# A change to a kernel

A Trainium2 kernel in raw Bass. Each change is traced through the code before it is run; then its result is given, and at the end why.

## The inputs

From the reference program:

~~~python
kernel_name = 'mk_recurrent_d2_jaxref_r4_1934f0'
~~~

The reference program's inputs, by name, type and shape:

~~~text
L0_attn_x: float32 [8, 512, 256]
L0_attn_w_qkv: float32 [768, 256]
L0_attn_w_out: float32 [256, 256]
L0_ffn_w_gate: int32 [768, 256]
L0_ffn_w_up: int32 [768, 256]
L0_ffn_w_down: int32 [256, 768]
L1_attn_in_proj_w: float32 [256, 768]
L1_attn_in_proj_b: float32 [768]
L1_attn_short_w: float32 [256, 1, 3]
L1_attn_short_b: float32 [256]
L1_attn_fw1: float32 [1, 64]
L1_attn_fb1: float32 [64]
L1_attn_fw2: float32 [64, 128]
L1_attn_fb2: float32 [128]
L1_attn_fw3: float32 [128, 512]
L1_attn_fb3: float32 [512]
L1_attn_out_w: float32 [256, 256]
L1_attn_out_b: float32 [256]
L1_ffn_wg1: float32 [256, 64]
L1_ffn_bg1: float32 [64]
L1_ffn_wg2: float32 [64, 40]
L1_ffn_bg2: float32 [40]
L1_ffn_We: float32 [20, 256, 256]
L1_ffn_be: float32 [20, 256]
~~~

## The kernel

This version passes the check below. Parts that the changes do not touch are left out, as marked.

~~~python
import math
import numpy as np
import concourse.bass as bass
from concourse import mybir
from contextlib import ExitStack
F32 = mybir.dt.float32
F32R = mybir.dt.float32r
F16 = mybir.dt.float16
I32 = mybir.dt.int32
U32 = mybir.dt.uint32
ALU = mybir.AluOpType
ACT = mybir.ActivationFunctionType
AX = mybir.AxisListType
P = 128
B, T, C = 8, 512, 256
NT = T // P
CC = C // P
NH, HD = 16, 16
NG, GH = 4, 4
SCALE = 1.0 / math.sqrt(HD)
FF = 768
NF = FF // P
# ... lines 23 to 25 left out
KS = 96
# ... lines 27 to 33 left out
HI, LO = 0, 1
EARLY = 3
FIRST_HALF = 3
ZW = 448
M0 = 64
PAIRS = ((HI, HI), (HI, LO), (LO, HI))
Q_PARTS, K_PARTS = zip(*PAIRS)
def at_least(eng, sem, value):
    if isinstance(value, int) and value <= 0:
        return
    eng.wait_ge(sem, value)
def program(nc, x, wqkvT, woutT, wguT, wdT, wg1, bg1, wg2, bg2, winT, bin_, short, wo2, bo2, fw1, fb1, fw2, fb2,
# ... lines 46 to 52 left out
    with ctx:
        sem = lambda name: ctx.enter_context(nc.semaphore(name))
# ... lines 55 to 76 left out
        nothing = keep("nothing", [P, C])
# ... lines 78 to 91 left out
        before = keep("before", [P, P], F16)
# ... lines 93 to 96 left out
        Wqkv = keep("Wqkv", [P, 2, CC, 3 * C], F32R)
# ... lines 98 to 104 left out
        Wd = keep("Wd", [P, NF, C], F32R)
        xnT_at = cursor[0]
        xnT = keep("xnT", [P, 2, CC, T], F32R)
        qs_at = cursor[0]
        qs = keep("qs", [KS, NH, T], F32R)
        ks = keep("ks", [KS, NH, T], F32R)
        V_at = cursor[0]
        V = keep("V", [P, NT, NH, 2 * HD])
# ... lines 113 to 141 left out
        Mneg = keep("Mneg", [P, 1, NT, GH])
        Mhi = keep("Mhi", [P, NT, GH], F32R)
        Mparts = keep("Mparts", [P, 2, GH, NT])
        mv = keep("mv", [P, NT, 2])
        veps = keep("veps", [P, NT])
        rstd = keep("rstd", [P, NT])
        early_at = cursor[0]
        mrow = keep("mrow", [2 * GH * NT, P])
        stats = keep("stats", [P, NT, 6])
        wes_at = cursor[0]
        (PT,), e1 = share(("PT", [P, 2, GH, 1280], F32))
        (sil, h32, h), e2 = share(("sil", [P, 2, T], F32), ("h32", [P, 2, T], F32), ("h", [P, NF, 2, T], F32R))
        assert 4 * T * (4 + 2 * FIRST_HALF) <= 4 * GH * 1280
        (st_qkv, st_gu, st_d, st_g1), e3 = share(
            ("st_qkv", [P, CC, 3 * C], F32), ("st_gu", [P, CC, 2 * FF], I32),
            ("st_d", [P, NF, C], I32), ("st_g1", [P, CC, P], F32))
# ... lines 158 to 232 left out
        e_in = [sem(f"e_in{n}") for n in range(NE // EACH)]
        E_IN = 16 * (CC + 1)
        PS = ctx.enter_context(nc.psum_tensor("PS", [P, 8, T], F32))
        def f(ap):
            return ap.bitcast(F32)
# ... lines 238 to 245 left out
        U = {n: sem("u_" + n) for n in """xT_in win_in inv_in wo_in edges vx_ps vx_sb conv0 conv tr v2_hi v2_lo vf_ps vf_sb
            dstep look y_ps o_sb s_ps s_sb""".split()}
        m_in = sem("m_in"); r_pool = sem("r_pool"); r_dve = sem("r_dve"); r_ps = sem("r_ps"); r_tab = sem("r_tab")
        t_hi = sem("t_hi"); t_lo = sem("t_lo"); f_ps = sem("f_ps"); f_sb = sem("f_sb")
        f_hi = sem("f_hi"); f_lo = sem("f_lo"); h_sb = sem("h_sb"); h_first = sem("h_first"); f_cf = sem("f_cf"); h_fix = sem("h_fix")
# ... lines 251 to 346 left out
        def split_v_high(act, b):
            act.wait_ge(U["tr"], b + 1)
            at_least(act, U["vf_ps"], 4 * b)
            act.activation(v2[:, HI, :, :].rearrange("p (a t) c -> p a (t c)", a=2), PS[:, 4:6, :], ACT.Copy
                           ).then_inc(U["v2_hi"], 1)
        def transformed(act, b):
            for n in range(4):
# ... lines 354 to 356 left out
                act.activation(Vf[:, n // 2, 2 * (n % 2):2 * (n % 2) + 2, :].rearrange("p q c -> p (q c)"),
                               PS[:, n, :], ACT.Copy).then_inc(U["vf_sb"], 1)
# ... lines 359 to 373 left out
        def split_v_low(dve, b):
            dve.wait_ge(U["v2_hi"], b + 1)
            dve.tensor_tensor(v2[:, LO, :, :].rearrange("p (a t) c -> p a (t c)", a=2), PS[:, 4:6, :],
                              f(v2[:, HI, :, :]).rearrange("p (a t) c -> p a (t c)", a=2), ALU.subtract
# ... lines 378 to 446 left out
        def gated(dve, b):
            for m in range(CC):
                dve.wait_ge(U["y_ps"], 2 * b + m + 1)
                if m == 0:
                    dve.wait_ge(U["vx_sb"], 4 * (b + 1))
                dve.tensor_tensor(o32[:, m, :], PS[:, 6 + m, :], x2_of(b, m), ALU.mult).then_inc(U["o_sb"], 1)
        def branch_out(dve, b, halves=range(2)):
            for n in halves:
                dve.wait_ge(U["s_ps"], 2 * b + n + 1)
                if n == 0:
                    dve.wait_ge(U["o_sb"], 2 * (b + 1))
                dve.tensor_tensor(s2[:, bass.ds(NT * b + 2 * n, 2), :],
                                  PS[:, 4 + n, :].rearrange("p (t c) -> p t c", t=2),
                                  bo2b[:, :].unsqueeze(1).to_broadcast([P, 2, C]), ALU.add
                                  ).then_inc(U["s_sb"], 1)
        def next_rows_T(act, b):
            act.dma_start(f(xT[:, :, :, :]), xn2T_parts[b]).then_inc(U["xT_in"], 16)
        def pe_turn(pe, b):
            last = b == B - 1
            if not last:
                project(pe, b + 1)
            back_first(pe, b)
            if not last:
                transposes(pe, b + 1)
            if last:
                back_second_halves(pe, b)
            else:
                back_second(pe, b)
# ... lines 475 to 481 stand in the diff
        names = """x_in ln_var ln_std ln_done tx xnT_hi xnT_lo qk_ps qk_hi qk_lo v_ps v_sb
            gu_ps silu_sb h32_sb h_hi h_lo h_lo_last down_ps g_sb ln2_var ln2_std ln2_done cnt counted counts_in ranked sent t2 xn2T_hi xn2T_lo hg_ps hg_sb
            lg_ps lg_in lge_sb x1_out xn2T_out xres_in unit maxed m_parts mt mrow_sb m_in st_ps
            exped masked pv ot_sb otr rinv_sb on_sb ont ont_0 ont_1 op y_sb x1_sb step spare_clear x1_half"""
        S = {n: sem("s_" + n) for n in names.split()}
        UNITS = ((3, (0, 1), 512), (3, (2, 3), 512), (2, (0, 1), 384), (2, (2, 3), 384),
                 (1, (0, 1, 2, 3), 256), (0, (0, 1, 2, 3), 128))
        NU = len(UNITS)
        BANK = (2, 0, 4, 6, 4, 6)
        PIECES = (((0, 0, 0),), ((1, 0, 512), (3, 384, 896)), ((2, 0, 1024),))
        WIDTH = (512, 512, 256)
        COL = {0: 0, 1: 512, 2: 1024, 3: 896}
        def slot_of(g, u):
            if g == 0:
                return 2 if u % 2 == 0 else 4
            return 2 * (((NU + 1) * g + u + 1) % 2)
        def scores_of_unit(slot, u):
            qt, heads, keys = UNITS[u]
            if keys > 256:
                return [PS[:, slot + n, 0:keys] for n in range(2)], PS[:, slot:slot + 2, 0:keys]
            if keys == 256:
                both = PS[:, slot:slot + 2, :].rearrange("p a (b k) -> p (a b) k", b=2)
                return [PS[:, slot + n // 2, 256 * (n % 2):256 * (n % 2) + 256] for n in range(4)], both
            return ([PS[:, slot, 128 * n:128 * n + 128] for n in range(4)],
                    PS[:, slot, :].rearrange("p (a k) -> p a k", a=4))
        S["mhi"] = sem("s_mhi")
        S["stack_in"] = [sem(f"s_stack_in{g}") for g in range(NG)]
        S["spilt"] = [sem(f"s_spilt{m}") for m in range(2)]
# ... lines 510 to 513 left out
        def route_step(dve, b, n, ins, wait=True):
# ... lines 515 to 517 left out
        def ranks(dve, b, bank, part):
            if part == 0:
                dve.wait_ge(S["counted"], b + 1)
                within = PS[:, bank, 0:NE * NT].rearrange("p (t e) -> p t e", t=NT)
                route_step(dve, b, 12, dve.tensor_tensor(
                    rank[:, :, :], within, next_row[:, :].unsqueeze(1).to_broadcast([P, NT, NE]), ALU.add))
# ... lines 524 to 542 left out
        def attention_sync(sp):
            def load_x(b):
                at_least(sp, S["ln_done"], NT * b)
                sp.dma_start(xin[:, :, :], x[b].rearrange("(t p) d -> p t d", p=P)).then_inc(S["x_in"], 16)
            def spill(b, pieces=range(4)):
# ... lines 548 to 550 left out
                for m, (src, n) in [(m, ((qhl, 0), (khl, 1))[m % 2]) for m in pieces]:
                    sp.wait_ge(S["qk_lo"], 4 * b + m + 1)
                    sp.dma_start(qk_parts[n, m // 2], f(src[:, m // 2, :, :])).then_inc(S["spilt"][m // 2], 16)
            def stack(b, g):
# ... lines 555 to 559 left out
                sp.dma_start(f(qs[M0:M0 + 2, GH * g:GH * g + GH, :]),
                             nothing[0:2, :].unsqueeze(1).to_broadcast([2, GH * T // C, C])
                             ).then_inc(S["stack_in"][g], 16)
                for n, (dst, parts) in enumerate(((qs, Q_PARTS), (ks, K_PARTS))):
                    for blk, part in enumerate(parts):
                        sp.dma_start(
                            f(dst[HD * blk:HD * blk + HD, GH * g:GH * g + GH, :]),
# ... lines 567 to 577 left out
            def rows_of_maxima(b, g):
                sp.wait_ge(S["mrow_sb"], NG * b + g + 1)
                sp.dma_start(f(qs[M0:M0 + 2, GH * g:GH * g + GH, :]), mrow[:, :]).then_inc(S["m_in"], 16)
            def clear_spare():
                sp.dma_start(slots_in.rearrange("(e r) d -> r e d", r=CAP)[0:P, :, :],
                             nothing[:, :].unsqueeze(1).to_broadcast([P, NE, C])).then_inc(S["spare_clear"], 16)
            def load_filter():
                sp.wait_ge(S["qk_ps"], 4 * B)
# ... lines 586 to 614 left out
                    if g < NG:
                        rows_of_maxima(b, g)
                    if g == 0 and not last:
                        spill(b + 1, range(4) if first else (3,))
                    if g == 0 and first:
                        load_x(b + 2)
                        load_res(b)
                    if g > 0 and not last:
                        stack(b + 1, g - 1)
                if first:
                    clear_spare()
            def load_weights():
                sp.dma_start(st_qkv[:, :, :], wqkvT.rearrange("(c p) n -> p c n", p=P)).then_inc(qkv_in, 16)
                sp.dma_start(ident[:, :], ident_c).then_inc(ident_in, 16)
                sp.dma_start(st_gu[:, :, :], wguT.rearrange("(c p) n -> p c n", p=P)).then_inc(gu_in, 16)
                sp.dma_start(st_d[:, :, :], wdT.rearrange("(c p) n -> p c n", p=P)).then_inc(d_in, 16)
                sp.dma_start(st_g1[:, :, :], wg1.rearrange("(c p) n -> p c n", p=P)).then_inc(g1_in, 16)
                sp.dma_start(Wout[:, :, :], woutT.rearrange("(c p) n -> p c n", p=P)).then_inc(rest_in, 16)
                sp.dma_start(Wg2[:, :], wg2).then_inc(rest_in, 16)
                sp.dma_start(bg1c[:, :], bg1).then_inc(rest_in, 16)
                sp.dma_start(bg2b[:, :], bg2.partition_broadcast(P)).then_inc(rest_in, 16)
                sp.dma_start(ramp[:, :], ramp_c.partition_broadcast(P)).then_inc(rest_in, 16)
                sp.dma_start(tile_col[:, :], ramp_c.rearrange("o p -> p o")).then_inc(rest_in, 16)
            load_x(0)
            load_weights()
# ... lines 640 to 647 stand in the diff
                sequence(b)
            sequence(B - 2, ahead=False)
            sp.wait_ge(S["xn2T_out"], 16 * (B - 2))
            sequence(B - 1, last=True, ahead=False)
            sp.wait_ge(S["xn2T_out"], 16 * (B - 1))
            load_convolution()
            sp.wait_ge(S["pv"], NG * B)
            load_experts(sp, 0)
            sp.wait_ge(e_in[0], 16)
            load_experts(sp, 1)
            sp.wait_ge(e_in[0], 32)
            store(B - 1)
            load_experts(sp, 2)
            sp.wait_ge(e_in[1], 16)
            load_experts(sp, 3)
            store_T(B - 1)
            sp.wait_ge(S["x1_out"], 16 * B)
            sp.wait_ge(S["ln2_done"], NT * B)
            load_biases(sp, 0)
            for n in range(4, EARLY_PIECES):
                sp.wait_ge(e_in[(n - 1) // CC], 16 * ((n - 1) % CC + 1))
                load_experts(sp, n)
            load_biases(sp, 1)
            sp.wait_ge(S["xn2T_out"], 16 * B)
            sp.wait_ge(S["spare_clear"], 16)
            sp.wait_ge(U["wo_in"], 16)
        def attention_tensor(pe):
            def split_products(out, lhs, rhs, chunks=CC, pairs=PAIRS):
                n, last = len(pairs) * chunks, None
                for c in range(chunks):
                    for i, j in pairs:
                        n -= 1
                        last = pe.matmul(out, lhs(i, c), rhs(j, c), start=last is None, stop=n == 0)
                return last
            def transposed_x(b):
                pe.wait_ge(S["ln_done"], NT * (b + 1))
                if not (isinstance(b, int) and b == 0):
                    pe.wait_ge(S["h32_sb"], NF * b - 1)
                for c in range(CC):
                    for t in range(NT):
                        last = pe.transpose(PS[:, 4 + c, P * t:P * t + P], xn[:, t, P * c:P * c + P], ident[:, :])
                last.then_inc(S["tx"], 1)
            def project_qk(b, tiles):
                for m in tiles:
                    if m == 0:
                        pe.wait_ge(S["xnT_hi"], b + 1)
                        pe.wait_ge(S["xnT_lo"], b + 1)
                        at_least(pe, S["g_sb"], 2 * b)
                    if m >= 2:
                        pe.wait_ge(S["qk_lo"], 4 * b + m - 1)
                    o = C * (m % 2) + P * (m // 2)
# ... lines 699 to 704 stand in the diff
                        at_least(pe, S["exped"], 48 * b)
                    if t == 2:
                        at_least(pe, S["ot_sb"], NG * b)
                    last = split_products(PS[:, 6 + t // 2, C * (t % 2):C * (t % 2) + C],
                                          lambda i, c: xnT[:, i, c, P * t:P * t + P],
                                          lambda j, c: Wqkv[:, j, c, 2 * C:3 * C])
                    if t % 2:
                        last.then_inc(S["v_ps"], 1)
            def gate_up(b, tiles, halves=range(2)):
                for i in tiles:
                    bank = BANK[i]
                    gate_first = halves[0] == 0
                    if not gate_first:
                        assert i < 2
                    elif i == 0:
                        at_least(pe, S["maxed"], NU * NG * b)
                        pe.wait_ge(S["xnT_hi"], b + 1)
                        pe.wait_ge(S["xnT_lo"], b + 1)
                    elif i == 1:
                        at_least(pe, S["mrow_sb"], NG * b)
                        if isinstance(b, int) and b == 0:
                            pe.wait_ge(S["qk_lo"], 4)
                    elif i == 2:
                        at_least(pe, S["exped"], 48 * b)
# ... lines 729 to 732 left out
                    for half in halves:
                        o = FF * half + P * i
                        last = split_products(PS[:, bank + half, :],
                                              lambda i_, c: Wgu[:, c, o:o + P],
                                              lambda j, c: xnT[:, j, c, :], pairs=((HI, HI), (HI, LO)))
                        last.then_inc(S["gu_ps"], 1)
            def down(b, first):
                at_least(pe, S["ont_0"], b)
                at_least(pe, S["ont_1"], b)
                if isinstance(b, int) and b == 0:
                    pe.wait_ge(S["qk_lo"], 4)
                for n in range(2):
                    if n == 1 and not first:
                        route_transposes(b - 1)
                    for i in range(NF):
# ... lines 748 to 753 left out
                        for t in (2 * n, 2 * n + 1):
                            for part in (HI, LO):
                                ins = pe.matmul(PS[:, n, C * (t % 2):C * (t % 2) + C],
                                                h[:, i, part, P * t:P * t + P], Wd[:, i, :],
                                                start=i == 0 and part == HI and t % 2 == 0,
                                                stop=i == NF - 1 and part == LO and t % 2 == 1,
# ... lines 760 to 812 left out
            def unit(b, g, u):
# ... lines 814 to 818 left out
                elif g == 0 and u == 1:
                    pe.wait_ge(S["xnT_lo"], up_to(b + 2))
                    pe.wait_ge(S["h32_sb"], NF * (b + 1))
                elif g == 1 and u == 0:
                    pe.wait_ge(S["qk_lo"], 4 * up_to(b + 2))
# ... lines 824 to 835 left out
                for n, (j, out) in enumerate(zip(heads, places)):
                    hd = GH * g + j
                    pe.matmul(out, qs[:, hd, P * qt:P * qt + P], ks[:, hd, 0:keys], start=n % a_bank == 0,
                              stop=False, skip_group_check=True)
                for n in range(len(heads) // a_bank):
                    diagonal = PS[:, slot + n, 0:keys * a_bank].rearrange("p (a k) -> p a k", a=a_bank)
                    last = pe.matmul(diagonal[:, :, keys - P:keys], ident16[:, :],
                                     mask16[:, :].unsqueeze(1).to_broadcast([P, a_bank, P]),
                                     start=False, stop=True, skip_group_check=True)
                last.then_inc(S["unit"], 1)
            def maxima_as_rows(b, g):
                slot = slot_of(g, NU)
                pe.wait_ge(S["m_parts"], NG * b + g + 1)
                pe.matmul(PS[0:2 * GH * NT, slot, 0:P], Mparts[:, :, :, :].rearrange("p r j t -> p (r j t)"),
                          ident[:, :], start=True, stop=True).then_inc(S["mt"], 1)
            def transposed_scores(b, g, j):
                hd = GH * g + j
                if hd == 0:
                    pe.wait_ge(S["xnT_lo"], up_to(b + 2))
# ... lines 855 to 857 left out
                for n, piece in enumerate(PIECES):
                    if hd > 0:
                        pe.wait_ge(S["exped"], 48 * b + 3 * (hd - 1) + n + 1)
                    for kt, col, _ in piece:
                        last = pe.matmul(PS[:, 4 + n, col:col + T - P * kt], ks[:, hd, P * kt:P * kt + P],
                                         qs[:, hd, P * kt:T], start=True, stop=True)
                    last.then_inc(S["st_ps"], 1)
            def values(b, g, tiles):
# ... lines 866 to 871 left out
                for kt in tiles:
                    for j in range(GH):
                        last = pe.matmul(PS[32 * j:32 * j + 32, 7, P * kt:T], V[:, kt, GH * g + j, :],
# ... lines 875 to 941 left out
            def sequence(b, first=False, last=False):
                gate_up(b, range(EARLY, NF))
                if not last:
                    transposed_x(b + 1)
                if first:
                    pe.wait_ge(d_sb, 1)
                down(b, first)
                if first:
                    pe.wait_ge(w_ms, 3)
# ... lines 951 to 955 left out
                for u in range(2, NU):
                    if not last and u < NU - 1:
                        project_qk(b + 1, (u - 2,))
# ... lines 959 to 961 left out
                if not last:
                    project_qk(b + 1, (3,))
                else:
                    filter_step(2)
                if not first:
                    route_hidden(b - 1, b + 1, 0)
                maxima_as_rows(b, 0)
                if not first:
                    route_hidden(b - 1, b + 1, 1)
                attention(b, first, last)
                heads_as_rows(b, last)
                if not last:
                    project_v(b + 1, (2, 3))
                else:
                    filter_spectrum(0, 1)
                output_transposes(b)
                if not last:
                    gate_up(b + 1, (2,))
                if first:
                    pe.wait_ge(rest_in, REST)
                    pe.wait_ge(g1_lo, 1)
                project_out(b)
                if last:
                    filter_spectrum(1, 0)
# ... lines 986 to 993 stand in the diff
            gate_up(0, (2,))
            sequence(0, first=True)
            with pe.Fori(1, B - 1) as b:
                sequence(b)
            sequence(B - 1, last=True)
            pe.wait_ge(t_lo, 2)
            pe.wait_ge(h_sb, 1)
            project(pe, 0, (0, 1))
            route_transposes(B - 1)
            project(pe, 0, (2,))
            for c in range(CC):
                route_hidden(B - 1, B, c)
            route_logits(B - 1)
            project(pe, 0, (3,))
            transposes(pe, 0)
            counts(B - 1, 3)
            pe.wait_ge(S["counts_in"], B)
            forward(pe, 0)
            pe.wait_ge(r_pool, 1)
            pe.wait_ge(r_dve, PLAN_STEPS)
            for n in range(2):
                last = pe.matmul(PS[:, 4, 128 * n:128 * n + NBLK], ones[:, :], spread[:, n, :], start=True, stop=True)
            last.then_inc(r_ps, 1)
        def attention_scalar(act):
            def split_x(b):
                act.wait_ge(S["tx"], b + 1)
                at_least(act, S["gu_ps"], 2 * NF * b)
                act.activation(xnT[:, HI, :, :], PS[:, 4:6, :], ACT.Copy).then_inc(S["xnT_hi"], 1)
            def split_qk(b):
                for m in range(4):
                    if m == 0:
                        at_least(act, S["on_sb"], NT * (b - 1))
                        at_least(act, S["ont"], b - 1)
                    act.wait_ge(S["qk_ps"], 4 * b + m + 1)
                    dst = khl if m % 2 else qhl
                    act.activation(dst[:, m // 2, HI, :], PS[:, m % 2, :], ACT.Copy).then_inc(S["qk_hi"], 1)
            def keep_v(b):
                for n in range(2):
                    act.wait_ge(S["v_ps"], 2 * b + n + 1)
                    if n == 0:
                        at_least(act, S["pv"], NG * b)
                    act.activation(V[:, 2 * n:2 * n + 2, :, 0:HD].rearrange("p t h d -> p (t h) d"),
                                   PS[:, 6 + n, :].rearrange("p (x d) -> p x d", d=HD), ACT.Copy
                                   ).then_inc(S["v_sb"], 1)
            def silu_of_gate(b, i):
                act.wait_ge(S["gu_ps"], 2 * NF * b + 2 * i + 1)
                if i == 0:
                    at_least(act, S["pv"], NG * b - 1)
                if i == FIRST_HALF:
                    at_least(act, S["pv"], NG * b)
                if i >= 2:
                    act.wait_ge(S["h32_sb"], NF * b + i - 1)
                act.activation(sil[:, i % 2, :], PS[:, BANK[i], :], ACT.Silu, scale=QSCALE
                               ).then_inc(S["silu_sb"], 1)
            def hidden(b, i):
                act.wait_ge(S["h32_sb"], NF * b + i + 1)
                if i == 0:
                    at_least(act, S["down_ps"], 2 * b)
                act.activation(h[:, i, HI, :], h32[:, i % 2, :], ACT.Copy).then_inc(S["h_hi"], 1)
# ... lines 1053 to 1063 left out
            def split_x1(b):
                act.wait_ge(S["t2"], b + 1)
                act.wait_ge(S["op"], 2 * (b + 1))
                act.activation(xn2T[:, HI, :, :], PS[:, 2:4, :], ACT.Copy).then_inc(S["xn2T_hi"], 1)
# ... lines 1068 to 1073 left out
            def exps(b, g, j):
# ... lines 1075 to 1079 left out
                hd = GH * g + j
# ... lines 1081 to 1084 left out
            def keep_heads(b, g):
# ... lines 1086 to 1089 left out
                act.activation(OT[:, g, :], PS[:, 7, :], ACT.Copy).then_inc(S["ot_sb"], 1)
            def attention(b, first, last):
                for s in range(1, NG + 2):
# ... lines 1093 to 1096 left out
                    if s == NG + 1 and not last:
                        silu_of_gate(b + 1, 0)
                        silu_of_gate(b + 1, 1)
                    if s <= NG:
                        for j in range(GH):
# ... lines 1102 to 1109 left out
            def filter_high():
                act.wait_ge(f_cf, 1)
                act.activation(v2[:, HI, :, :], Zf[:, :, :], ACT.Copy).then_inc(f_hi, 1)
            def spectrum_imaginary(half):
                act.wait_ge(f_ps, 5 + 2 * half)
                act.activation(HB[:, half, :, :].rearrange("p a c -> p (a c)"), PS[:, SPECTRUM_BANK[half, 1], :],
                               ACT.Copy).then_inc(h_sb, 1)
            def spectrum_real(half):
                act.wait_ge(f_ps, 4 + 2 * half)
                for dst in (HA, HN):
                    act.activation(dst[:, half, :, :].rearrange("p a c -> p (a c)"),
                                   PS[:, SPECTRUM_BANK[half, 0], :], ACT.Copy).then_inc(h_sb, 1)
            def split_output(b):
# ... lines 1123 to 1125 left out
                act.activation(OnT[:, 0, :], PS[:, 0, :], ACT.Copy).then_inc(S["ont_0"], 1)
            def sequence(b, first=False, last=False):
                for i in range(EARLY, NF):
                    silu_of_gate(b, i)
                    hidden(b, i)
                gate_of_output(b, first, last)
                if last:
                    act.wait_ge(m_in, 16 * 8)
                    act.activation(Fwd[:, HI, :, :], st_f[:, :, :], ACT.Copy).then_inc(t_hi, 1)
                if last:
                    filter_hidden()
                if not last:
                    split_qk(b + 1)
                if not first:
                    route_hidden(b - 1)
                if last:
                    filter_high()
                attention(b, first, last)
                if not last:
                    hidden(b + 1, 0)
                    hidden(b + 1, 1)
                    keep_v(b + 1)
                if last:
                    act.wait_ge(U["win_in"], 16 * 3)
                    act.activation(Win[:, HI, :, :], st_win[:, :, :], ACT.Copy).then_inc(t_hi, 1)
                    spectrum_imaginary(0)
                split_output(b)
# ... lines 1153 to 1178 stand in the diff
            sequence(B - 1, last=True)
            spectrum_real(1)
            spectrum_imaginary(1)
            projected(act, 0, (0, 1))
            first_tap(act, 0)
            act.activation(idle_a[:, :], neghalf[:, 0:1], ACT.Gelu)
            split_x1(B - 1)
            projected(act, 0, (2,))
            route_hidden(B - 1)
            route_exps(B - 1)
            projected(act, 0, (3,))
            split_v_high(act, 0)
            transformed(act, 0)
        def attention_vector(dve):
            NORM_X = (xin, stats, mv, veps, rstd, xn, "ln_var", "ln_std", "ln_done")
            NORM_X1 = (xres, stats2, mv2, veps2, rstd2, xn2, "ln2_var", "ln2_std", "ln2_done")
            def norm_stats(b, norm):
                src, st, _, _, _, _, var_sem, _, _ = norm
                if norm is NORM_X:
                    dve.wait_ge(S["x_in"], 16 * (b + 1))
                else:
                    dve.wait_ge(S["x1_sb"], b + 1)
                for t in range(NT):
                    last = dve.bn_stats(st[:, t, :], src[:, t, :])
                last.then_inc(S[var_sem], 1)
# ... lines 1204 to 1224 left out
            def split_x(b):
                dve.wait_ge(S["xnT_hi"], b + 1)
                dve.tensor_tensor(xnT[:, LO, :, :], PS[:, 4:6, :], f(xnT[:, HI, :, :]), ALU.subtract
                                  ).then_inc(S["xnT_lo"], 1)
            def split_qk(b, tiles):
                for m in tiles:
                    dve.wait_ge(S["qk_hi"], 4 * b + m + 1)
                    dst = khl if m % 2 else qhl
                    dve.tensor_tensor(dst[:, m // 2, LO, :], PS[:, m % 2, :], f(dst[:, m // 2, HI, :]),
                                      ALU.subtract).then_inc(S["qk_lo"], 1)
            def gated(b, i):
                dve.wait_ge(S["gu_ps"], 2 * NF * b + 2 * i + 2)
                dve.wait_ge(S["silu_sb"], NF * b + i + 1)
                if i >= 2:
                    dve.wait_ge(S["h_hi"], NF * b + i - 1)
                    dve.wait_ge(S["h_lo"], (NF - 1) * b + i - 1)
                dve.scalar_tensor_tensor(out=h32[:, i % 2, :], in0=PS[:, BANK[i] + 1, :], scalar=QSCALE,
                                         in1=sil[:, i % 2, :], op0=ALU.mult, op1=ALU.mult
                                         ).then_inc(S["h32_sb"], 1)
            def last_hidden_low(b):
                dve.wait_ge(S["h_hi"], NF * (b + 1))
                dve.tensor_tensor(h[:, NF - 1, LO, :], h32[:, (NF - 1) % 2, :], f(h[:, NF - 1, HI, :]), ALU.subtract
                                  ).then_inc(S["h_lo_last"], 1)
            def route_logits(b):
                dve.wait_ge(S["lg_ps"], b + 1)
                logits = PS[:, 7, 0:P].rearrange("p (t e) -> p t e", t=NT)[:, :, 0:NE]
                route_step(dve, b, 1, dve.tensor_tensor(
                    lg[:, :, :], logits, bg2b[:, :].unsqueeze(1).to_broadcast([P, NT, NE]), ALU.add))
                route_step(dve, b, 2, dve.tensor_reduce(out=small[:, 0, :], in_=lg[:, :, :], op=ALU.max, axis=AX.X))
                dve.tensor_tensor(lg[:, :, :], lg[:, :, :],
                                  small[:, 0, :].unsqueeze(2).to_broadcast([P, NT, NE]),
                                  ALU.subtract).then_inc(S["lg_in"], 1)
            def route_choice(b, part):
                if part == 0:
# ... lines 1259 to 1261 left out
                    route_step(dve, b, 5, dve.tensor_tensor(lg[:, :, :], lge[:, :, :],
                                                       small[:, 2, :].unsqueeze(2).to_broadcast([P, NT, NE]), ALU.mult))
# ... lines 1264 to 1276 left out
                if part == 3:
                    for k in range(TOPK):
                        route_step(dve, b, 10 + k, dve.tensor_tensor(
                            onehot[:, k, :, :], ramp[:, 0:NE].unsqueeze(1).to_broadcast([P, NT, NE]),
                            chf[:, :, k].unsqueeze(2).to_broadcast([P, NT, NE]), ALU.is_equal), wait=k > 0)
# ... lines 1282 to 1292 left out
            def parts_of_maxima(b, g):
# ... lines 1294 to 1298 left out
                dve.tensor_copy(by_tile(HI), f(Mhi[:, :, :]))
                dve.tensor_tensor(by_tile(LO), Mneg[:, 0, :, :], f(Mhi[:, :, :]), ALU.subtract
                                  ).then_inc(S["m_parts"], 1)
            def rows_of_maxima(b, g):
# ... lines 1303 to 1305 left out
                dve.tensor_copy(mrow[:, :], PS[0:2 * GH * NT, slot, 0:P]).then_inc(S["mrow_sb"], 1)
            def filter_rows():
                dve.wait_ge(f_ps, 3)
                for n in range(2):
                    made_ = dve.tensor_tensor(Zf[:, 2 * n:2 * n + 2, :],
                                              PS[:, n, :].rearrange("p (t c) -> p t c", t=2),
                                              fb3b[:, :].unsqueeze(1).to_broadcast([P, 2, C]), ALU.add)
                made_.then_inc(f_cf, 1)
            def filter_low():
                dve.wait_ge(f_hi, 1)
                dve.tensor_tensor(v2[:, LO, :, :], Zf[:, :, :], f(v2[:, HI, :, :]), ALU.subtract
                                  ).then_inc(f_lo, 1)
            def first_group(b, first, last):
                maxima(b, 0, 0)
                maxima(b, 0, 1)
                for u in range(2, NU):
                    if not last and u < NU - 2:
                        split_qk(b + 1, (u - 2,))
# ... lines 1324 to 1327 left out
                else:
                    split_qk(b + 1, (2,))
                rows_of_maxima(b, 0)
                if not last:
                    split_qk(b + 1, (3,))
# ... lines 1333 to 1353 left out
            def normed_heads(b):
                for qt in range(NT):
# ... lines 1356 to 1362 left out
                    dve.tensor_tensor(On[:, qt, :].rearrange("p (h d) -> p h d", d=HD), heads[:, :, 0:HD],
                                      rinv[:, qt, :].unsqueeze(2).to_broadcast([P, NH, HD]), ALU.mult
# ... lines 1365 to 1399 left out
            def sequence(b, first=False, last=False, ahead=True):
                gated(b, 3)
                if not first:
                    norm_stats(b - 1, NORM_X1)
                gated(b, 4)
                if not first:
                    norm_variance(b - 1, NORM_X1)
                gated(b, 5)
# ... lines 1408 to 1418 left out
                if not last:
                    gated(b + 1, 0)
                    gated(b + 1, 1)
                normed_heads(b)
                split_output(b)
                if not last:
                    gated(b + 1, 2)
# ... lines 1426 to 1435 left out
            def split_x1(b):
                dve.wait_ge(S["xn2T_hi"], b + 1)
                dve.tensor_tensor(xn2T[:, LO, :, :], PS[:, 2:4, :], f(xn2T[:, HI, :, :]), ALU.subtract
# ... lines 1439 to 1472 left out
                for n in range(2):
                    step(dve.tensor_scalar(spread[:, n, :], ident[:, 0:NBLK], col[:, n:n + 1], None, ALU.mult))
                tables = made[0]
                step(dve.tensor_tensor(per[:, 6, :], per[:, a, :], per[:, 0, :], ALU.subtract))
                dve.scalar_tensor_tensor(out=shift[:, :], in0=per[:, 6, :], scalar=-float(P), in1=first_row[:, :],
                                         op0=ALU.mult, op1=ALU.add)
                step(dve.tensor_scalar(per[:, 7, :], per[:, 3, :], float(P), None, ALU.max))
                dve.scalar_tensor_tensor(out=more[:, :], in0=per[:, 0, :], scalar=float(P), in1=per[:, 7, :],
                                         op0=ALU.mult, op1=ALU.subtract)
                assert tables + 2 == made[0]
                assert tables == PLAN_STEPS
                dve.wait_ge(r_ps, 1)
                dve.tensor_scalar(block_expert[:, :], PS[:, 4, 0:NBLK], float(NE - 1), None, ALU.min
                                  ).then_inc(r_tab, 1)
                dve.tensor_copy(block_row[:, :], PS[:, 4, 128:128 + NBLK]).then_inc(r_tab, 1)
            def clear_queries(g):
                dve.memset(f(qs[:, GH * g:GH * g + GH, :]), 0.0).then_inc(q_zero, 1)
            dve.memset(nothing[:, :], 0.0).then_inc(q_zero, 1)
            clear_queries(0)
            clear_queries(1)
            norm(0, NORM_X)
            dve.wait_ge(qkv_hi, 1)
            dve.tensor_tensor(Wqkv[:, LO, :, :], st_qkv[:, :, :], f(Wqkv[:, HI, :, :]), ALU.subtract
                              ).then_inc(qkv_lo, 1)
# ... lines 1497 to 1512 stand in the diff
            dve.tensor_scalar(next_row[:, :], ramp[:, 0:NE], float(CAP), None, ALU.mult)
            sequence(0, first=True)
            with dve.Fori(1, B - 2) as b:
                sequence(b)
            sequence(B - 2, ahead=False)
            sequence(B - 1, last=True, ahead=False)
            norm_variance(B - 1, NORM_X1)
            norm_rows(B - 1, NORM_X1)
            short_filter(dve, 0)
            split_x1(B - 1)
            route_logits(B - 1)
            for part in range(4):
                route_choice(B - 1, part)
            for part in range(2):
                ranks(dve, B - 1, 3, part)
            split_v_low(dve, 0)
            block_tables()
        def attention_gpsimd(pool):
            def power(b, ve, rs, var_sem, std_sem):
                pool.wait_ge(S[var_sem], 3 * b + 3)
                pool.tensor_tensor(rs[:, :], ve[:, :], neghalf[:, :], ALU.pow).then_inc(S[std_sem], 1)
            def hidden_low(b, i):
                pool.wait_ge(S["h_hi"], NF * b + i + 1)
                pool.tensor_tensor(h[:, i, LO, :], h32[:, i % 2, :], f(h[:, i, HI, :]), ALU.subtract
                                   ).then_inc(S["h_lo"], 1)
            def masks(b, ahead):
                for g in range(NG):
                    if g == NG - 1 and ahead:
                        power(b + 2, veps, rstd, "ln_var", "ln_std")
                    for j in range(GH):
                        pool.wait_ge(S["exped"], 48 * b + 3 * (GH * g + j + 1))
                        pool.tensor_tensor(idle_p[:, GH * g + j:GH * g + j + 1], neghalf[:, 0:1],
# ... lines 1545 to 1552 left out
            def sequence(b, first=False, last=False, ahead=True):
                hidden_low(b, 3)
                hidden_low(b, 4)
                if not first:
                    power(b - 1, veps2, rstd2, "ln2_var", "ln2_std")
                if last:
                    pool.wait_ge(t_hi, 1)
                    pool.tensor_tensor(Fwd[:, LO, :, :], st_f[:, :, :], f(Fwd[:, HI, :, :]), ALU.subtract
                                       ).then_inc(t_lo, 1)
                masks(b, ahead)
                if last:
                    pool.memset(vt[:, :, 0:1], 0.0)
                    pool.memset(vt[:, :, T + 1:T + 2], 0.0).then_inc(U["edges"], 1)
                    pool.wait_ge(S["ln_done"], NT * B)
                    pool.memset(ones[:, :], 1.0).then_inc(r_pool, 1)
                if not first:
                    pool.wait_ge(S["spare_clear"], 16)
                    pool.wait_ge(S["ranked"], b)
                    pool.wait_ge(S["ln2_done"], NT * b)
                    pool.tensor_tensor(idle_v[:, 1:2], neghalf[:, 0:1], neghalf[:, 0:1], ALU.mult)
                    for k in range(2):
                        send(pool, 0, k)
                if not last:
                    hidden_low(b + 1, 0)
                    hidden_low(b + 1, 1)
                if not first:
                    for t in range(1, NT):
                        for k in range(2):
# ... lines 1581 to 1587 stand in the diff
            pool.affine_select(out=before[:, :], in_=ones16[:, :], compare_op=ALU.is_gt, fill=0.0, base=0,
# ... lines 1589 to 1604 stand in the diff
            sequence(0, first=True)
            with pool.Fori(1, B - 2) as b:
                sequence(b)
            sequence(B - 2, ahead=False)
            sequence(B - 1, last=True, ahead=False)
            pool.wait_ge(t_hi, 2)
            pool.tensor_tensor(Win[:, LO, :, :], st_win[:, :, :], f(Win[:, HI, :, :]), ALU.subtract
                               ).then_inc(t_lo, 1)
            power(B - 1, veps2, rstd2, "ln2_var", "ln2_std")
            pool.wait_ge(S["ranked"], B)
            pool.wait_ge(S["ln2_done"], NT * B)
            pool.tensor_tensor(idle_v[:, 1:2], neghalf[:, 0:1], neghalf[:, 0:1], ALU.mult)
            for t in range(NT):
                for k in range(TOPK):
                    send(pool, t, k)
        xb_in = [sem(f"xb_in{h_}") for h_ in range(AHEAD // HALF)]
        yb_out = [sem(f"yb_out{h_}") for h_ in range(2)]
        transposed = sem("e_tr_of")
        NI = NBLK // RING
        POS_PARTS = 8
        def pos_in_blocks(dve, part):
            def step(n, ins):
                ins.then_inc(U["look"], 1)
                dve.wait_ge(U["look"], n)
            flat = lambda ap: ap.rearrange("p b t k -> p (b t k)")
            by_expert = lambda ap: ap.unsqueeze(2).to_broadcast([P, B * NT * TOPK, NE])
            of_expert = lambda ap: ap.unsqueeze(1).to_broadcast([P, B * NT * TOPK, NE])
# ... lines 1632 to 1655 left out
        def load_block(sp, block, row, after=0):
# ... lines 1657 to 1659 left out
        W = {n: sem("e_" + n + "_of") for n in "xT out kept".split()}
# ... lines 1661 to 1723 left out
        def experts_scalar(act):
            def turn(i, last=False):
                for u in range(RING):
                    act.wait_ge(transposed, RING * i + u + 1)
                    at_least(act, W["out"], RING * (i - 1) + u + 1)
                    act.activation(xbT[:, u, :, :].rearrange("p c k -> p (c k)"), PS[:, u % HALF, 0:C],
                                   ACT.Copy).then_inc(W["xT"], 1)
# ... lines 1731 to 1780 left out
        X = {n: sem("x_" + n) for n in "idle prem acc_sb sg_sb prod out_sb".split()}
        for n in ("x1_in", "got", "stored"):
            X[n] = [sem(f"x_{n}{e}") for e in range(2)]
# ... lines 1784 to 1865 left out
        def convolution_vector(dve):
            dve.wait_ge(U["wo_in"], 32)
            for b in range(B):
# ... lines 1869 to 1881 left out
                if not last:
# ... lines 1883 to 1885 left out
                    gated(dve, b)
                    second_choice(dve, b)
                else:
                    second_choice(dve, b)
                    branch_out(dve, b - 1, (1,))
                    gated(dve, b)
# ... lines 1892 to 1983 left out
~~~

## The check

Each version is built for the chip and then run in the instruction-level simulator with its race detector on. The run must end, and the outputs must be finite and agree with the reference within bounds. A version can fail by a data race, a semaphore race, a deadlock, NaN or inf, wrong values, a read of memory that it has not written, or a refusal by the build. The simulator fills memory that was never written with NaN and refuses most reads of bytes that still belong to an earlier tile. The race detector takes semaphore waits and drains, with what follows from them, as order. Queue order serves between TensorE's matmuls and transposes, except in the row-tile case below; on another engine it does not order a compute instruction's write after an earlier compute instruction's read, whatever the distance. It also counts as data races, when nothing orders them, two engines on one PSUM bank and 32-partition quadrant, reads included; two matmuls from different row tiles of one tiling mode into one bank and quadrant; and two Pool instructions in which different Q7 cores both read or both write the same 16 partitions, the cores being counted from each operand's start partition. A wait on an engine's compute instruction covers its earlier compute instructions. Most reads of SBUF or PSUM bytes last written under another tensor's name are refused, padding included.

## Change 1, to the kernel above

~~~diff
--- before.py
+++ after.py
@@ -475,7 +475,7 @@
                 forward(pe, b + 1)
             project_out(pe, b, last)
         qkv_in = sem("qkv_in"); ident_in = sem("ident_in"); gu_in = sem("gu_in"); d_in = sem("d_in"); g1_in = sem("g1_in")
-        rest_in = sem("rest_in"); w_ms = sem("w_ms"); k_zero = sem("k_zero"); k_set = sem("k_set"); q_zero = sem("q_zero")
+        rest_in = sem("rest_in"); w_ms = sem("w_ms"); k_ones = sem("k_ones"); q_zero = sem("q_zero"); q_cleared = sem("q_cleared")
         v_ones = sem("v_ones"); qkv_hi = sem("qkv_hi"); qkv_lo = sem("qkv_lo"); g1_hi = sem("g1_hi"); g1_lo = sem("g1_lo")
         gu_sb = sem("gu_sb"); d_sb = sem("d_sb"); id16 = sem("id16")
         REST = 16 * 6
@@ -640,8 +640,11 @@
             load_x(1)
             spill(0)
             for g in range(NG):
-                sp.wait_ge(k_set, g + 1)
-                sp.wait_ge(q_zero, g + 2)
+                sp.wait_ge(k_ones, g + 1)
+                if g < 2:
+                    sp.wait_ge(q_zero, g + 2)
+                else:
+                    sp.wait_ge(q_cleared, g - 1)
                 stack(0, g)
             sequence(0, first=True)
             with sp.Fori(1, B - 2) as b:
@@ -699,6 +702,24 @@
                     split_products(PS[:, m % 2, :],
                                    lambda i, c: Wqkv[:, i, c, o:o + P],
                                    lambda j, c: xnT[:, j, c, :]).then_inc(S["qk_ps"], 1)
+            def project_qk_first(m):
+                o = C * (m % 2) + P * (m // 2)
+                if m >= 2:
+                    pe.wait_ge(S["qk_lo"], m - 1)
+                n = 0
+                for i, j in ((HI, HI), (LO, HI), (HI, LO)):
+                    if m == 0 and i == j:
+                        pe.wait_ge(S["xnT_hi"], 1)
+                        pe.wait_ge(qkv_hi, 1)
+                    if m == 0 and i == LO:
+                        pe.wait_ge(qkv_lo, 1)
+                    if m == 0 and j == LO:
+                        pe.wait_ge(S["xnT_lo"], 1)
+                    for c in range(CC):
+                        last = pe.matmul(PS[:, m % 2, :], Wqkv[:, i, c, o:o + P], xnT[:, j, c, :],
+                                         start=n == 0, stop=n == 5)
+                        n += 1
+                last.then_inc(S["qk_ps"], 1)
             def project_v(b, tiles):
                 for t in tiles:
                     if t == 0:
@@ -986,8 +1007,8 @@
                     filter_spectrum(1, 1)
             pe.wait_ge(ident_in, 16)
             transposed_x(0)
-            pe.wait_ge(qkv_lo, 1)
-            project_qk(0, range(4))
+            for m in range(4):
+                project_qk_first(m)
             pe.wait_ge(gu_sb, 1)
             gate_up(0, (0, 1))
             project_v(0, range(NT))
@@ -1153,26 +1174,32 @@
                 if not last:
                     silu_of_gate(b + 1, 2)
                     hidden(b + 1, 2)
+            act.wait_ge(q_zero, 1)
+            for g in (2, 3):
+                act.activation(qs[:, GH * g:GH * g + GH, :].rearrange("p h t -> p (h t)"),
+                               nothing[0:KS, 0:1].to_broadcast([KS, GH * T]), ACT.Copy).then_inc(q_cleared, 1)
             act.wait_ge(qkv_in, 16)
             act.activation(Wqkv[:, HI, :, :], st_qkv[:, :, :], ACT.Copy).then_inc(qkv_hi, 1)
             split_x(0)
-            act.wait_ge(d_in, 16)
-            act.activation(Wd[:, :, :], st_d[:, :, :], ACT.Copy).then_inc(d_sb, 1)
             split_qk(0)
+            for i in range(EARLY):
+                if i == 0:
+                    act.wait_ge(gu_sb, 1)
+                    act.wait_ge(qkv_lo, 1)
+                if i == 2:
+                    act.wait_ge(v_ones, 1)
+                    keep_v(0)
+                    act.wait_ge(d_in, 16)
+                    act.activation(Wd[:, :, :], st_d[:, :, :], ACT.Copy).then_inc(d_sb, 1)
+                    act.wait_ge(d_sb, 1)
+                silu_of_gate(0, i)
+                hidden(0, i)
             act.wait_ge(g1_in, 16)
             act.activation(Wg1[:, HI, :, :], st_g1[:, :, :], ACT.Copy).then_inc(g1_hi, 1)
             act.wait_ge(ident_in, 16)
             act.activation(ident16[:, :], ident[:, :], ACT.Copy).then_inc(id16, 1)
-            for i in range(EARLY):
-                if i == 0:
-                    act.wait_ge(gu_sb, 1)
-                    act.wait_ge(qkv_lo, 1)
-                    act.wait_ge(g1_lo, 1)
-                silu_of_gate(0, i)
-                hidden(0, i)
-            act.wait_ge(v_ones, 1)
+            act.wait_ge(g1_lo, 1)
             act.wait_ge(rest_in, REST)
-            keep_v(0)
             sequence(0, first=True)
             with act.Fori(1, B - 1) as b:
                 sequence(b)
@@ -1497,16 +1524,12 @@
             split_x(0)
             dve.wait_ge(gu_in, 16)
             dve.tensor_copy(Wgu[:, :, :], st_gu[:, :, :]).then_inc(gu_sb, 1)
-            split_qk(0, (0,))
-            clear_queries(2)
-            split_qk(0, (1,))
-            clear_queries(3)
-            split_qk(0, (2, 3))
+            split_qk(0, range(4))
+            for i in range(EARLY):
+                gated(0, i)
             dve.wait_ge(g1_hi, 1)
             dve.tensor_tensor(Wg1[:, LO, :, :], st_g1[:, :, :], f(Wg1[:, HI, :, :]), ALU.subtract
                               ).then_inc(g1_lo, 1)
-            for i in range(EARLY):
-                gated(0, i)
             norm(1, NORM_X)
             dve.wait_ge(rest_in, REST)
             dve.tensor_scalar(first_row[:, :], ramp[:, 0:NE], float(CAP), None, ALU.mult)
@@ -1581,7 +1604,16 @@
                             send(pool, t, k)
                 if not last:
                     hidden_low(b + 1, 2)
+            def keys_of_ones(g):
+                pool.memset(f(ks[:, GH * g:GH * g + GH, :]), 1.0).then_inc(k_ones, 1)
             pool.memset(neghalf[:, :], -0.5)
+            keys_of_ones(0)
+            keys_of_ones(1)
+            power(0, veps, rstd, "ln_var", "ln_std")
+            pool.wait_ge(S["ln_done"], NT)
+            keys_of_ones(2)
+            keys_of_ones(3)
+            pool.memset(V[:, :, :, :], 1.0).then_inc(v_ones, 1)
             pool.memset(mask16[:, :], 0.0).then_inc(w_ms, 1)
             pool.memset(ones16[:, :], 1.0).then_inc(w_ms, 1)
             pool.wait_ge(w_ms, 2)
@@ -1589,16 +1621,6 @@
                                pattern=[[1, P]], channel_multiplier=-1)
             pool.affine_select(out=mask16[:, :], in_=mask16[:, :], compare_op=ALU.is_ge, fill=MASK, base=0,
                                pattern=[[-1, P]], channel_multiplier=1).then_inc(w_ms, 1)
-            for g in range(NG):
-                if g == 2:
-                    power(0, veps, rstd, "ln_var", "ln_std")
-                pool.memset(f(ks[:, GH * g:GH * g + GH, :]), 0.0).then_inc(k_zero, 1)
-            pool.memset(V[:, :, :, :], 1.0).then_inc(v_ones, 1)
-            pool.wait_ge(k_zero, NG)
-            pool.wait_ge(v_ones, 1)
-            for g in range(NG):
-                pool.memset(f(ks[M0:M0 + 2, GH * g:GH * g + GH, :]), 1.0).then_inc(k_set, 1)
-            pool.wait_ge(k_set, NG)
             for i in range(EARLY):
                 hidden_low(0, i)
             power(1, veps, rstd, "ln_var", "ln_std")
~~~

### Trace

1. Hunks in order.
 - Semaphores: `k_zero` and `k_set` go, `k_ones` and `q_cleared` come.
 - SP start: `stack(0, g)` waits on `k_ones`, and on `q_zero` for g<2 or `q_cleared` for g=2,3.
 - PE: new `project_qk_first(m)`, banks 0 and 1, with waits spread among its products; it replaces `project_qk(0, range(4))`.
 - ACT start: clears `qs` groups 2,3; `keep_v(0)` and the `Wd` copy move into the EARLY loop; the `g1_lo` wait moves after it.
 - DVE start: two clears removed; `gated(0, i)` comes before the `Wg1` LO step.
 - Pool start: whole `ks` groups set to 1.0; `power(0)` and the `V` memset come before the masks; the zero-then-set sequence is gone.

2. Semaphore budget and counts. Two names leave and two arrive, so the total is unchanged. `q_zero` rises to 1 (`nothing`), 2 and 3 (groups 0, 1). SP at g=0 waits 2, and at g=1 waits 3. `q_cleared` is raised once per ACT clear: g=2 waits 1, g=3 waits 2. `k_ones` reaches 4, and SP waits 1 to 4. Each has a single incrementing engine, and no wait exceeds its total.

3. Does a `ks` full of ones alter scores? `stack` overwrites rows 0 to 47 of `qs` and `ks` (three blocks of 16). Rows 64 and 65 of `ks` must be 1.0 and are. Rows 48 to 63 and 66 to 95 of `ks` are now 1.0 instead of 0, but those rows of `qs` are zero in every group, by DVE for 0,1 and ACT for 2,3. `rows_of_maxima` writes only `qs[M0:M0 + 2...]`. Each extra product is 1*0, so the values are unchanged and finite.

4. Is the ACT clear legal and ordered? Its input is `nothing[0:KS, 0:1]`, broadcast to [96, 2048]; its output is `qs` as F32R, 96 partitions and 2048 contiguous elements, both in SBUF. `act.wait_ge(q_zero, 1)` covers the DVE write of `nothing`. The DMA writes into groups 2 and 3 follow `q_cleared` on SP. PE reads of `qs` come after those stacks; their exact wait lines are left out, but `S["stack_in"]` serves that purpose. Ordered.

5. `project_qk_first`. For m=0: (HI,HI) waits `xnT_hi` and `qkv_hi`; (LO,HI) has i=LO and waits `qkv_lo`; (HI,LO) waits `xnT_lo`. The products are Wqkv[i] with xnT[j], the same three as PAIRS. n runs 0 to 5: start at 0, stop at 5, one `qk_ps` each, 4 in all. m=1 uses bank 1, fresh. m=2 waits `qk_lo` 1 before reusing bank 0, m=3 waits 2 for bank 1. The DVE subtraction concurrently reads banks 4,5 and writes the LO half of `xnT`, which PE has not yet read. No bank meets another engine.

6. Does the EARLY loop overwrite staging data still needed? In the shared region, bytes per partition: `sil` 0-4096, `h32` 4096-8192, `h` from 8192 with 4096 per i. Staging: `st_qkv` 0-6144, `st_gu` 6144-18432, `st_d` 18432-24576, `st_g1` 24576-25600.
 - i=0,1: `sil`, `h32` and h up to 16384 touch only `st_qkv` and `st_gu`. ACT waits `gu_sb` and `qkv_lo`; the latter also follows ACT's own `qkv_hi` read.
 - DVE's `h32` write after its own `st_gu` read is ordered through `silu_sb`, which ACT raises after waiting on those semaphores.
 - i=2: h 16384-20480 touches `st_d`. ACT runs the `Wd` copy and then `act.wait_ge(d_sb, 1)`, closing its own write-after-read for i=3. Pool's LO part follows `h_hi` 3.
 - `st_g1` is first met by i=4 (24576-28672), in `sequence(0)`, after `act.wait_ge(g1_lo, 1)`, while i=3 (20480-24576) touches only `st_d`. The dropped early `g1_lo` wait is not needed for i<3.

7. Deadlock around the reordered starts. PE runs qk, gate_up 0 and 1, project_v, gate_up 2. ACT's `split_qk(0)` needs `qk_ps` only, then silu 0 and 1 against DVE's gated 0 and 1. `keep_v(0)` needs `v_ps` 1 and 2, which PE gives without needing ACT's i=2. It also needs `v_ones`: Pool reaches that after `ln_done` 4, from DVE's `norm(0)`, which of Pool's work needs only `power(0)`. DVE's `gated(0, 2)` needs `h_hi` 1 and `h_lo` 1; Pool reaches `hidden_low(0, 0)` after the masks, with no wait on DVE's later work. Then ACT raises `g1_hi`, DVE raises `g1_lo`, then `norm(1)` gets `power(1)` after `hidden_low(0, 2)`. No cycle appears.

8. PSUM. `project_v` writes banks 6,7; `keep_v` reads bank 6 after `v_ps` 1, while PE may write bank 7. gate_up i=2 uses banks 4,5, whose earlier readers ended by `xnT_lo`, awaited by PE. i=1 uses banks 0,1 after `qk_lo` 4. gate_up 3 reuses banks 6,7; its waits are partly in left-out lines, but `keep_v` only moved earlier on ACT, so it is now complete before `silu_of_gate(0, 2)`. No new conflict.

9. Pool neighbours. Formerly `pool.wait_ge(w_ms, 2)` stood between the `neghalf` memset and `power(0)`; now there are two `ks` memsets and an `ln_var` wait. Is the read of `neghalf` unordered? It is a read after a write on the same Pool lanes, not a write after a read. The Trainium skill's page "GPSIMD Engine Reference" says each Q7 core serves its own 16 partitions and starts the next instruction when its share of the last is finished; the danger it names is reading partitions another core wrote. Both start at partition 0, so the cores agree, and two long memsets intervene. No printed semaphore from Pool covers the memset, so this stays a small residual risk.

10. Other removed waits. `k_zero` ordered the zeroing before the setting of the same rows; now each `ks` group is written once by Pool. The dropped Pool `v_ones` wait protected nothing in the new order: `keep_v` has its own. `w_ms` still reaches 3, with the affine selects after the wait for 2.

11. Weighing. The riskiest new access is ACT's write of h over `st_d`, closed by `act.wait_ge(d_sb, 1)`; the `neghalf` read without its former wait is the remaining doubt. Counts, values and progress all hold, so the forecast is a pass.

Verdict before the run: it passes the check (chance of passing: 82 in 100).

### Result

The version failed with a data race.

~~~text
RaceCondition: Single-core race (core 0)
READ(neghalf_92) without proper synchronization with prior op WRITE(neghalf_92) which is Pool instruction #5, but this READ is only synchronized with Pool instructions through #4.
Prior Instruction I-11858 :  PL Memset out=[dt.float32@neghalf_92_set:[[4, 128], [1, 4]]] mode=Const constant=3204448256 
Current Instruction I-11862 :  PL TensorTensor wait:S[s_ln_var]>=3 out=[dt.float32@rstd_111_set:[[4, 128], [1, 4]]] in=[dt.float32@veps_110_set:[[4, 128], [1, 4]], dt.float32@neghalf_92_set:[[4, 128], [1, 4]]] op=AluOpType.pow  update:S[s_ln_std]++1
~~~

## Trying a fix

Step 9's residual risk is the fault: Pool #5 is the `neghalf` memset (I-11858), and `power(0)` (I-11862) is covered only through #4. It lost the `w_ms` wait by moving. A wait on `k_ones`, raised by the intervening Pool memsets, supplies completion; later `neghalf` reads follow it.

~~~diff
--- before.py
+++ after.py
@@ -1610,4 +1610,5 @@
             keys_of_ones(0)
             keys_of_ones(1)
+            pool.wait_ge(k_ones, 2)
             power(0, veps, rstd, "ln_var", "ln_std")
             pool.wait_ge(S["ln_done"], NT)
~~~

The count of 2 is reached by the two `ks` memsets, both behind the `neghalf` memset in Pool's queue, so the wait covers that write before `power(0)`. It depends on no other engine, so it closes no cycle, and the third `k_ones` increment comes after it. No semaphore or space is added. What remains is a second fault hidden behind this one, perhaps where the start of ACT or DVE was reordered against left-out lines. Chance of passing: 85 in 100.

The patched version passed the check.

The run confirms that `pool.wait_ge(k_ones, 2)` removes the reported race and that no second fault shows; the patched version was not run on a chip. It cures the fault with a real completion wait and keeps the change's new order. A count of 1 would already cover the `neghalf` memset; waiting for 2 also holds `power(0)` until `keys_of_ones(1)` completes, so any overlap with that memset is given up.

## Why change 1 failed

The check takes semaphore waits and drains as order and lets queue order serve between TensorE's matmuls and transposes (row tiles apart), not between two Pool compute instructions, so a Pool compute instruction's read of bytes that an earlier Pool compute instruction wrote needs a wait or a drain. Before the change, `pool.wait_ge(w_ms, 2)` gave it: Pool memsets issued after `neghalf` raise `w_ms`, and a wait on an engine's compute instruction covers its earlier compute instructions.

On a chip: writer and reader are both shown as 128 partitions of 4 elements, and the skill page on GPSIMD names stale reads only for partitions another core wrote in the preceding instruction. It does not promise same-core safety, so harm is unclear; not run.

The trace in hindsight. Step 9 reached the place and the lost wait, then argued it down: "It is a read after a write on the same Pool lanes, not a write after a read." That sentence is true, but the check's sentence on a write after an earlier read gives no licence for this pair. The intervening memsets raise `k_ones`, but nothing on Pool waited for it, so distance gave no order. Step 9's own "No printed semaphore from Pool covers the memset" is inexact, since `k_ones` is raised behind the memset; that no wait before `power(0)` covers it should have been the finding. Step 11 ranked it below ACT's write of `h`, which was ordered, left it as "the remaining doubt" and forecast a pass.

Step 10 weighed the removed `k_zero` and `v_ones` waits but, for `w_ms`, looked at its total and the affine selects; it did not come back to what the wait for 2 had given `power(0)`.

To carry over. When an instruction of an engine other than TensorE is moved ahead of a self-wait such as `pool.wait_ge(w_ms, 2)`, list every earlier access of that engine that the wait covered and that conflicts with the moved instruction, a write with a read or a write, or a read with a write. Find another wait, direct or through another engine, or a drain between the two; memsets in between do not count as one.
